# A change to a kernel

A Trainium2 kernel in raw Bass. Each change is traced through the code before it is run; then its result is given, and at the end why.

## The inputs

From the reference program:

~~~python
kernel_name = 'mk_conv_seq_d1_conv_nhwc128_r4_9134ee'
~~~

The reference program's inputs, by name, type and shape:

~~~text
x: float32 [8, 16, 128, 32]
L0_conv_g1: float32 [32]
L0_conv_b1: float32 [32]
L0_conv_qkv_w: float32 [32, 96]
L0_conv_qkv_b: float32 [96]
L0_conv_rpb: float32 [441, 4]
L0_conv_proj_w: float32 [32, 32]
L0_conv_proj_b: float32 [32]
L0_conv_g2: float32 [32]
L0_conv_b2: float32 [32]
L0_conv_fc1_w: float32 [32, 128]
L0_conv_fc1_b: float32 [128]
L0_conv_fc2_w: float32 [128, 32]
L0_conv_fc2_b: float32 [32]
~~~

## The kernel

This version passes the check below. Parts that the changes do not touch are left out, as marked.

~~~python
from contextlib import ExitStack
import concourse.bass as bass
from concourse import mybir
B, H, W, C = 8, 16, 128, 32
HEADS, HD = 4, 8
WH, WW, SHIFT = 4, 32, 2
TOK = WH * WW
GW = W // WW
NG = H // WH
WPI = GW * NG
F = 4 * C
IMG = WPI * C
SCALE = HD ** -0.5
EPS = 1e-5
SLOT_PARTS = ((0, 0, 0, 1, 2, 1), (2, 1, 0, 0, 0, 1))
HIGH, MID, LOW = 0, 1, 2
AUX = 6
NBUF = 3
ROW = GW * 2 * NG * TOK
PAIRS = B * WPI // 2
PPI = WPI // 2
GROUPS = PAIRS // 2
OCTETS = PAIRS // 4
LEAD = 4
AV_LAG = 2
NPROB = 4
_WIDTHS = dict(g1=1, b1=1, qkb=1, qks=1, colscale=128, wqk=128, ident=128, id3=32,
# ... lines 28 to 32 left out
NPCOL = _at
PSPLIT = PCOL["g2"][0]
def swin_kernel(nc, x, params, rel_i_in, rel_j_in, aux_in, scratch, rel_scratch, out):
    fp32, bf16 = mybir.dt.float32, mybir.dt.bfloat16
    ALU, ACT, AX = mybir.AluOpType, mybir.ActivationFunctionType, mybir.AxisListType
    with ExitStack() as ctx:
        def sb(name, shape, dt=fp32):
            return ctx.enter_context(nc.sbuf_tensor(name, shape, dt))
        def sem(name):
            return ctx.enter_context(nc.semaphore(name))
        def two(name):
            return [sem(name + "0"), sem(name + "1")]
        X = sb("X", [128, B * IMG])
        par = sb("par", [128, NPCOL])
        def P(name):
            lo, hi = PCOL[name]
            return par[:, lo:hi]
        rel_i = sb("rel_i", [128, 2, 2, TOK], bf16)
        rel_j = sb("rel_j", [128, GW, 2, 2, TOK], bf16)
# ... lines 52 to 94 left out
        def psum(name, cols):
            return ctx.enter_context(nc.psum_tensor(name, [128, cols], fp32))
        ps1, ps2, pq = psum("ps1", 1024), psum("ps2", 1024), psum("pq", 1024)
        pav, pch = psum("pav", 512), psum("pch", 512)
        Q0, Q1 = pq[:, 0:512], pq[:, 512:1024]
        FC1 = (ps1, pq, ps2)
        def first_home(j):
            return ps2 if j in (1, 3) else ps1
        def mlp_home(m, lo):
            return (pav, pch)[m % 2] if m < B - 1 else (Q1 if lo else Q0)
        d_x = [sem(f"d_x{b}") for b in range(B)]
        d_par, d_reli, d_relj = two("d_par"), sem("d_reli"), sem("d_relj")
# ... lines 107 to 119 left out
                                                   sem("pb_ready"))
        ident_ready, reli_ready = sem("ident_ready"), sem("reli_ready")
        relj_hi, relj_rest, relj_mid, relj_low = sem("relj_hi"), sem("relj_rest"), sem("relj_mid"), sem("relj_low")
        sum_done, mean_done, xc_done, sq_done = two("sum_done"), two("mean_done"), two("xc_done"), two("sq_done")
        vsum_done, var_done, rstd_done, yn_done = two("vsum_done"), two("var_done"), two("rstd_done"), two("yn_done")
        yTp_done = two("yTp_done")
        yT_done, yT2_done, xpb_done, xmb_done = sem("yT_done"), sem("yT2_done"), sem("xpb_done"), sem("xmb_done")
        qk_done, hi_done, rest_done = sem("qk_done"), sem("hi_done"), sem("rest_done")
        mid_done, lo_done, vp_done, va_done = sem("mid_done"), sem("lo_done"), sem("vp_done"), sem("va_done")
        s1_done, max_done, mT_done = sem("s1_done"), sem("max_done"), sem("mT_done")
        mhi_done, mmid_done = sem("mhi_done"), sem("mmid_done")
        s2_done, exp_done, av_done = sem("s2_done"), sem("exp_done"), sem("av_done")
        oT_done, otok_done, rec_done, on_done = sem("oT_done"), sem("otok_done"), sem("rec_done"), sem("on_done")
        onTp_done, onT_done, proj_done, x2_done = (sem("onTp_done"), sem("onT_done"), sem("proj_done"),
                                                   sem("x2_done"))
        fc1_done, gelu_done, fc2_done = sem("fc1_done"), sem("gelu_done"), sem("fc2_done")
        mtok_done, res_done, xT_done = sem("mtok_done"), sem("res_done"), sem("xT_done")
        rel_raw, rel_rest = prob[:, 2, 0:512], prob[:, 3, 0:512]
        block = ctx.enter_context(nc.Block())
        def after(eng, s, count):
            if count > 0:
                eng.wait_ge(s, count)
        def first_norm(n):
            return (1, 0) if n == 1 else (0, max(n - 1, 0))
        def second_norm(m):
            return 1, m + 1
        def img(b):
            return X[:, b * IMG:(b + 1) * IMG]
        def per_window(t):
            return t.rearrange("p (n c) -> p n c", c=C)
        def slot(n, i):
            return i if n == 0 else 1 - i
        def low_parts(n, i):
            return 2 * n + i if n else 1
        def gather_first(eng, part, qk):
            eng.wait_ge(d_scr[part], 16)
            eng.wait_ge((zero_q, zero_k)[qk][0], 1)
            for s in range(6):
                if SLOT_PARTS[qk][s] == part:
                    dst = (q_rows, k_rows)[qk][s:128:8, 0, :].rearrange("p (a n) -> p a n", n=512)
                    src = scratch[0, part].rearrange("u a k e n -> k e (u a) n")[qk]
                    eng.dma_start(dst[:, 4:8], src[:, 4:8]).then_inc(d_first, 16)
        def window_rows(P_, hh, wi):
            at = ((P_ % PPI // 2 * 2 + hh) * NG + 2 * (P_ % 2) + wi) * TOK
            return slice(at, at + TOK)
        def gathered(n):
            return 16 * (13 * (n // NBUF) + (12 if n % NBUF else 0))
        def gather(eng, n, part, qk):
            eng.wait_ge(d_scr[part], 16 * (n + 1))
            if n >= NBUF:
                eng.wait_ge(s2_done, PPI * (n - NBUF + 1))
            else:
                eng.wait_ge((zero_q, zero_k)[qk][n], 1)
            for s in range(6):
                if SLOT_PARTS[qk][s] == part:
                    dst = (q_rows, k_rows)[qk][s:128:8, n % NBUF, :].rearrange("p (a n) -> p a n", n=512)
                    src = scratch[n % 2, part].rearrange("u a k e n -> k e (u a) n")[qk]
                    eng.dma_start(dst, src).then_inc(d_qk[n % NBUF], 16)
        FIRST = -LEAD
        @block.sync
        def _(sp):
            sp.dma_start(img(0), x[:, 0:IMG]).then_inc(d_x[0], 16)
            sp.dma_start(img(1), x[:, IMG:2 * IMG]).then_inc(d_x[1], 16)
            sp.dma_start(par[:, PSPLIT:], params[:, PSPLIT:]).then_inc(d_par[1], 16)
            sp.dma_start(prob[:, 2, 0:512], rel_j_in).then_inc(d_relraw, 16)
            sp.dma_start(img(2), x[:, 2 * IMG:3 * IMG]).then_inc(d_x[2], 16)
            sp.dma_start(prob[:, 0, 0:512], rel_i_in).then_inc(d_reli, 16)
            sp.dma_start(aux_first[:].bitcast(fp32),
                         aux_in.rearrange("k j n -> (k j) n")[:, 0:ROW // 4].rearrange("r (a n) -> a r n", n=256)) \
                .then_inc(d_aux_first, 16)
            def aux_rows(i):
                lo = 0 if i else ROW // 2
                sp.wait_ge(zero_q[i], 1)
                sp.dma_start(q_rows[AUX:128:8, i, lo:].bitcast(fp32), aux_in[0, :, lo // 2:]).then_inc(d_aux[i], 16)
                sp.wait_ge(zero_k[i], 1)
                sp.dma_start(k_rows[AUX:128:8, i, lo:].bitcast(fp32), aux_in[1, :, lo // 2:]).then_inc(d_aux[i], 16)
            for i in range(2):
                aux_rows(i)
            sp.dma_start(img(3), x[:, 3 * IMG:4 * IMG]).then_inc(d_x[3], 16)
            for part in range(3):
                sp.wait_ge((relj_hi, relj_mid, relj_low)[part], 1)
                sp.dma_start(rel_scratch[part].rearrange("j c n -> c j n"), rel_parts[:, part, :]).then_inc(d_relscr, 16)
            def scatter(n, part):
                if n > 2:
                    sp.wait_ge(d_qk[(n - 2) % NBUF], gathered(n - 2))
                if n == 2:
                    sp.wait_ge(d_first, 192)
                sp.wait_ge((hi_done, mid_done, lo_done)[part], low_parts(n, 1) if part == LOW else 2 * n + 2)
                sp.dma_start(scratch[n % 2, part].rearrange("u a k e n -> (a k e) u n"),
                             parts[:, n % 2, part, :, :]).then_inc(d_scr[part], 16)
            def clear_max(n):
                sp.wait_ge(s2_done, PPI * (n - NBUF + 1))
                dst = q_rows[AUX:128:32, n % NBUF, :].bitcast(fp32)
                sp.dma_start(dst, aux_in[0, 0:1, :].to_broadcast([4, ROW // 2])).then_inc(d_qk[n % NBUF], 16)
            def send_max(k):
                b, wx = k // GW, k % GW
                for at, t, done in ((AUX, m_hi, mhi_done), (AUX + 32, m_mid, mmid_done)):
                    sp.wait_ge(done, k + 1)
                    sp.dma_start(q_rows[at:128:64, b % NBUF, wx * 1024:(wx + 1) * 1024],
                                 t[:, k % 2, :]).then_inc(d_m[k % 2], 16)
            def scatter_first(part):
                sp.wait_ge((hi_done, mid_done, lo_done)[part], low_parts(0, 1) if part == LOW else 2)
                sp.dma_start(scratch[0, part, 1].rearrange("a k e n -> (a k e) n"),
                             parts[:, 0, part, 1, :]).then_inc(d_scr[part], 16)
            scatter_first(HIGH)
            sp.wait_ge(d_relscr, 48)
            sp.dma_start(rel_j[0:96].rearrange("p c e h n -> p (c e h n)"),
                         rel_scratch.rearrange("a j c n -> (a j) (c n)")).then_inc(d_relj, 16)
            scatter_first(MID)
            gather_first(sp, HIGH, 0)
            scatter_first(LOW)
            gather_first(sp, HIGH, 1)
            gather_first(sp, LOW, 0)
            gather_first(sp, LOW, 1)
            for p in range(FIRST, PAIRS):
                b, s = p // PPI, p % PPI
                n = b + 2
                if p % 2 == 0 and 0 <= (p + 2) // 2 < GROUPS:
                    send_max((p + 2) // 2)
                if s == 0 and 2 <= b + 1 < B:
                    gather(sp, b + 1, LOW, 0)
                    gather(sp, b + 1, LOW, 1)
                if p == -2:
                    scatter(1, HIGH)
                    scatter(1, MID)
                    gather(sp, 1, HIGH, 0)
                if p == 0:
                    scatter(1, LOW)
                    gather(sp, 1, HIGH, 1)
                    gather(sp, 1, MID, 0)
                    gather(sp, 1, LOW, 0)
                    gather(sp, 1, LOW, 1)
                if p == 3:
                    aux_rows(2)
                if s == (1 if b else 3) and b + 4 < B:
                    sp.dma_start(img(b + 4), x[:, (b + 4) * IMG:(b + 5) * IMG]).then_inc(d_x[b + 4], 16)
                if 2 <= n < B:
                    if s == 3 and n >= NBUF:
                        clear_max(n)
                    if s == 4:
                        scatter(n, HIGH)
                    if s == 5:
                        scatter(n, MID)
                        gather(sp, n, HIGH, 0)
                    if s == 6:
                        scatter(n, LOW)
                        gather(sp, n, HIGH, 1)
                    if s == 7:
                        gather(sp, n, MID, 0)
                        gather(sp, n, MID, 1)
            for m in range(B - 1):
                sp.wait_ge(res_done, m + 1)
                sp.dma_start(out[:, m * IMG:(m + 1) * IMG], res[:, m % 2, :]).then_inc(d_out[m % 2], 16)
            for half in range(2):
                sp.wait_ge(res_done, B + half)
                sp.dma_start(out[:, (B - 1) * IMG + 256 * half:(B - 1) * IMG + 256 * (half + 1)],
                             res[:, 1, 256 * half:256 * (half + 1)]).then_inc(d_out[1], 16)
            sp.wait_ge(d_out[0], 16 * (B // 2))
            sp.wait_ge(d_out[1], 16 * (B // 2 + 1))
        @block.gpsimd
        def _(pool):
            pool.memset(sel[:].rearrange("p k s n -> p (k s n)").bitcast(fp32), 0.0).then_inc(sel_zero, 1)
            pool.memset(q_rows[:, 0, ROW // 2:].bitcast(fp32), 0.0).then_inc(zero_q[0], 1)
            pool.memset(neghalf[:], -0.5).then_inc(half_ready, 1)
            def values_home(i):
                pool.memset(va[:, i], 0.0).then_inc(va_ready, 1)
                pool.wait_ge(va_ready, 2 * i + 1)
                pool.memset(va[:, i, 16:].rearrange("p (n c) -> p n c", c=32)[:, :, HD:HD + 1],
                            1.0).then_inc(va_ready, 1)
            values_home(0)
            pool.wait_ge(half_ready, 1)
            pool.wait_ge(sel_zero, 1)
            pool.wait_ge(d_par[0], 16)
            for qk in range(2):
                lo = PCOL["id3"][0] + 16 * qk
                for part in range(4):
                    at = [i for i in range(7) if (SLOT_PARTS[qk] + (3,))[i] == part]
                    step = at[1] - at[0] if len(at) > 1 else 1
                    dst = sel[:, qk, part, :].rearrange("p (j s) -> p j s", s=8)[:, :, at[0]:at[-1] + 1:step]
                    pool.tensor_copy(dst, par[:, lo:lo + 16].unsqueeze(2).to_broadcast([128, 16, len(at)])) \
                        .then_inc(sel_ready, 1)
            def mean_of(t):
                i, seq = t
                pool.wait_ge(sum_done[i], seq + 1)
                after(pool, xc_done[i], seq)
                pool.tensor_scalar(mean[:, i, :], ssum[:, i, :], 1.0 / C, None, ALU.mult).then_inc(mean_done[i], 1)
            def variance_of(t):
                i, seq = t
                pool.wait_ge(vsum_done[i], seq + 1)
                after(pool, rstd_done[i], seq)
                pool.tensor_scalar(var[:, i, :], vsum[:, i, :], 1.0 / C, EPS, ALU.mult, ALU.add).then_inc(var_done[i], 1)
            def center(t, n):
                i, seq = t
                pool.wait_ge(mean_done[i], seq + 1)
                after(pool, yn_done[i], seq)
                pool.tensor_tensor(per_window(xc[:, i, :]), per_window(img(n)),
                                   mean[:, i, :].unsqueeze(2).to_broadcast([128, WPI, C]),
                                   ALU.subtract).then_inc(xc_done[i], 1)
            def power(t):
                i, seq = t
                pool.wait_ge(var_done[i], seq + 1)
                after(pool, yn_done[i], seq)
                pool.tensor_tensor(rstd[:, i, :], var[:, i, :], neghalf[:], ALU.pow).then_inc(rstd_done[i], 1)
            def scale(t):
                i, seq = t
                pool.wait_ge(rstd_done[i], seq + 1)
                pool.wait_ge(xc_done[i], seq + 1)
                if i == 1 and seq:
                    after(pool, yT2_done, seq - 1)
                else:
                    after(pool, yTp_done[i], seq)
                pool.tensor_tensor(per_window(yn[:, i, :]), per_window(xc[:, i, :]),
                                   rstd[:, i, :].unsqueeze(2).to_broadcast([128, WPI, C]),
                                   ALU.mult).then_inc(yn_done[i], 1)
            def low_part(n, i):
                pool.wait_ge(mid_done, 2 * n + i + 1)
                after(pool, d_scr[LOW], 16 * (n - 1))
                u = slot(n, i)
                pool.tensor_tensor(parts[:, n % 2, LOW, u, :], rest[:, u, :], parts[:, n % 2, MID, u, :],
                                   ALU.subtract).then_inc(lo_done, 1)
            def square(t):
                i, seq = t
                pool.wait_ge(xc_done[i], seq + 1)
                pool.wait_ge(vsum_done[i], seq)
                pool.tensor_tensor(sq[:, i, :], xc[:, i, :], xc[:, i, :], ALU.mult).then_inc(sq_done[i], 1)
            def add_proj_bias(b):
                pool.wait_ge(pb_ready, 1)
                pool.wait_ge(xc_done[first_norm(b)[0]], first_norm(b)[1] + 1)
                pool.tensor_tensor(per_window(img(b)), per_window(img(b)),
                                   pb[:].unsqueeze(1).to_broadcast([128, WPI, C]), ALU.add).then_inc(xpb_done, 1)
            def add_mlp_bias(m):
                pool.wait_ge(xc_done[1], m + 2)
                pool.tensor_tensor(per_window(img(m)), per_window(img(m)),
                                   P("fc2b").unsqueeze(1).to_broadcast([128, WPI, C]), ALU.add).then_inc(xmb_done, 1)
# ... lines 354 to 365 left out
            for p in range(0, PAIRS + 1):
                b, s = p // PPI, p % PPI
                n = b + 2
                if s == 0 and 0 <= b - 2 < B - 2:
# ... lines 370 to 399 left out
        def _(dve):
            dve.memset(zero[:], 0.0).then_inc(zero_ready, 1)
            dve.memset(k_rows[:, 0, ROW // 2:].bitcast(fp32), 0.0).then_inc(zero_k[0], 1)
            def sums(t, n):
                i, seq = t
                after(dve, xc_done[i], seq)
                dve.tensor_reduce(ssum[:, i, :], per_window(img(n)), AX.X, ALU.add).then_inc(sum_done[i], 1)
            def means(t, n):
                i, seq = t
                sums(t, n)
                dve.wait_ge(sum_done[i], seq + 1)
                dve.tensor_scalar(mean[:, i, :], ssum[:, i, :], 1.0 / C, None, ALU.mult).then_inc(mean_done[i], 1)
            def square_sums(t):
                i, seq = t
                dve.wait_ge(sq_done[i], seq + 1)
                after(dve, rstd_done[i], seq)
                dve.tensor_reduce(vsum[:, i, :], per_window(sq[:, i, :]), AX.X, ALU.add).then_inc(vsum_done[i], 1)
            def variances(t):
                i, seq = t
                square_sums(t)
                dve.wait_ge(vsum_done[i], seq + 1)
                dve.tensor_scalar(var[:, i, :], vsum[:, i, :], 1.0 / C, EPS, ALU.mult, ALU.add).then_inc(var_done[i], 1)
            def center(t, n):
                i, seq = t
                dve.wait_ge(mean_done[i], seq + 1)
                after(dve, yn_done[i], seq)
                dve.tensor_tensor(per_window(xc[:, i, :]), per_window(img(n)),
                                  mean[:, i, :].unsqueeze(2).to_broadcast([128, WPI, C]),
                                  ALU.subtract).then_inc(xc_done[i], 1)
            def scale(t):
                i, seq = t
                if i == 1 and seq:
                    after(dve, yT2_done, seq - 1)
                dve.wait_ge(rstd_done[i], seq + 1)
                dve.tensor_tensor(per_window(yn[:, i, :]), per_window(xc[:, i, :]),
                                  rstd[:, i, :].unsqueeze(2).to_broadcast([128, WPI, C]),
                                  ALU.mult).then_inc(yn_done[i], 1)
            def remainder(n, i, src):
                if n > 1:
                    dve.wait_ge(lo_done, low_parts(n - 1, i))
                elif n == 1:
                    dve.wait_ge((lo_done, lo_first)[i], 1)
                dve.wait_ge(hi_done, 2 * n + i + 1)
                u = slot(n, i)
                dve.scalar_tensor_tensor(rest[:, u, :], src, qk_bias[:], parts[:, n % 2, HIGH, u, :],
                                         ALU.add, ALU.subtract).then_inc(rest_done, 1)
            def row_max(j):
                k = j // 2
                if j % 2 == 0:
                    after(dve, mT_done, k - 1)
                dve.wait_ge(s1_done, j + 1)
                dst = negm[:, k % 2].rearrange("p (a g) -> p a g", g=NG)[:, :, 2 * (j % 2):2 * (j % 2) + 2]
                dve.tensor_reduce(dst, first_home(j)[:].rearrange("p (a u n) -> p a u n", u=2, n=TOK), AX.X, ALU.max,
                                  negate=True).then_inc(max_done, 1)
            def middle_max(k):
                dve.wait_ge(mhi_done, k + 1)
                after(dve, d_m[k % 2], 32 * (k // 2))
                dve.tensor_tensor(m_mid[:, k % 2, :], Q1[0:16, 0:TOK], m_hi[:, k % 2, :],
                                  ALU.subtract).then_inc(mmid_done, 1)
            def normalize(q):
                dve.wait_ge(otok_done, q + 1)
                o = pch[:].rearrange("p (n c) -> p n c", c=16)
                after(dve, on_done, q)
                dve.reciprocal(rec[:].unsqueeze(2), o[:, :, HD:HD + 1]).then_inc(rec_done, 1)
                dve.wait_ge(rec_done, q + 1)
                dve.tensor_tensor(onorm[:].rearrange("p (n d) -> p n d", d=HD), o[:, :, 0:HD],
                                  rec[:].unsqueeze(2).to_broadcast([128, 32, HD]), ALU.mult).then_inc(on_done, 1)
            def add_attention(q):
                dve.wait_ge(proj_done, q + 1)
                dve.wait_ge(xpb_done, q // 2 + 1)
                xs = img(q // 2).rearrange("p (g t c) -> p t g c", g=NG, t=GW)[:, 2 * (q % 2):2 * (q % 2) + 2]
                dve.tensor_tensor(xs, xs, pch[:, 0:256].rearrange("p (t g c) -> p t g c", t=2, g=NG),
                                  ALU.add).then_inc(x2_done, 1)
            def mlp_tokens(m, lo=0, hi=512):
                dve.wait_ge(fc2_done, m + 1 + lo // 256)
                after(dve, res_done, m)
                dve.transpose(m_tok[:, lo:hi], mlp_home(m, lo)[:, lo:hi]).then_inc(mtok_done, 1)
            def add_residual(m, lo=0, hi=512):
                dve.wait_ge(mtok_done, m + 1 + lo // 256)
                dve.wait_ge(xmb_done, m + 1)
                after(dve, d_out[m % 2], 16 * (m // 2))
                dve.tensor_tensor(res[:, m % 2, lo:hi], m_tok[:, lo:hi], img(m)[:, lo:hi], ALU.add).then_inc(res_done, 1)
            def channels_second(m):
                i, seq = second_norm(m)
                dve.wait_ge(yn_done[i], seq + 1)
                dve.transpose(yT2[:, m, :], yn[:, i, :]).then_inc(yT2_done, 1)
            def square(t):
                i, seq = t
                dve.wait_ge(xc_done[i], seq + 1)
                after(dve, vsum_done[i], seq)
                dve.tensor_tensor(sq[:, i, :], xc[:, i, :], xc[:, i, :], ALU.mult).then_inc(sq_done[i], 1)
# ... lines 491 to 495 left out
            dve.wait_ge(w_ready, 1)
            dve.tensor_scalar(wqk[:], wqk_c[:], P("g1"), None, ALU.mult).then_inc(w_ready, 1)
            variances(first_norm(0))
            dve.wait_ge(d_x[1], 16)
# ... lines 500 to 509 left out
            dve.tensor_copy(b1wide[:], P("b1").to_broadcast([128, 128])).then_inc(w_ready, 1)
            dve.tensor_scalar(wv[:], P("wv"), P("g1"), None, ALU.mult).then_inc(w_ready, 1)
            dve.tensor_scalar(w1[:], P("w1"), P("g2"), None, ALU.mult).then_inc(w_ready, 1)
            dve.wait_ge(d_x[2], 16)
            means(first_norm(2), 2)
            dve.wait_ge(relj_mid, 1)
            dve.tensor_tensor(rel_parts[:, LOW, :], rel_rest, rel_parts[:, MID, :], ALU.subtract).then_inc(relj_low, 1)
            scale(first_norm(1))
            dve.wait_ge(b_ready, 1)
            remainder(0, 0, pch[:])
            remainder(0, 1, pav[:])
            dve.wait_ge(b_ps, 2)
            dve.tensor_scalar(v_bias[:], Q0[:, 0:128], P("vb"), None, ALU.add).then_inc(b_ready, 1)
            dve.wait_ge(mid_done, 1)
            dve.wait_ge(rest_done, 1)
            dve.tensor_tensor(parts[:, 0, LOW, 0, :], rest[:, 0, :], parts[:, 0, MID, 0, :], ALU.subtract) \
                .then_inc(lo_first, 1)
            dve.tensor_tensor(f_bias[:], Q0[:, 128:129], P("fc1b"), ALU.add).then_inc(b_ready, 1)
            dve.wait_ge(pb_ps, 1)
            dve.tensor_tensor(pb[:], Q0[:, 256:256 + C], P("pb"), ALU.add).then_inc(pb_ready, 1)
            dve.wait_ge(sel_done, 1)
            dve.tensor_copy(k_rows[:, 0, 0:1024], ps2[:]).then_inc(k_first, 1)
            dve.wait_ge(sel_done, 2)
            dve.tensor_copy(k_rows[:, 0, 1024:1536], pch[:]).then_inc(k_first, 1)
            row_max(0)
            row_max(1)
            variances(first_norm(2))
            middle_max(0)
            row_max(2)
            row_max(3)
            remainder(1, 0, pav[:])
            remainder(1, 1, pch[:])
            def copy_oT(q):
                dve.wait_ge(av_done, 4 * q + 4)
                dve.wait_ge(otok_done, q)
                dve.tensor_copy(oT[:], pav[:]).then_inc(oT_done, 1)
            def copy_onT(q):
                dve.wait_ge(onTp_done, q + 1)
                dve.wait_ge(proj_done, q)
                dve.tensor_copy(onT[:], pch[:, 0:256]).then_inc(onT_done, 1)
            for p in range(PAIRS):
                b, s = p // PPI, p % PPI
                n = b + 2
                if p % 4 == 0 and 0 <= (p - 8) // 4 < OCTETS:
                    add_attention((p - 8) // 4)
                if s == 0 and 3 <= b + 3 < B:
                    dve.wait_ge(d_x[b + 3], 16)
                    sums(first_norm(b + 3), b + 3)
                if p % 4 == 2 and 0 <= (p - 6) // 4 < OCTETS:
                    normalize((p - 6) // 4)
                if p >= 0 and n < B and s in (1, 3):
                    remainder(n, s // 2, (Q1, Q0)[s // 2])
                if s == 6 and 0 <= b - 2 < B - 2:
                    channels_second(b - 2)
                if s == 4 and 0 <= b - 1 < B - 2:
                    dve.wait_ge(x2_done, 2 * b)
                    sums(second_norm(b - 1), b - 1)
                if s == 5 and 3 <= b + 3 < B:
                    square_sums(first_norm(b + 3))
                if s == 7 and 0 <= b - 1 < B - 2:
                    square_sums(second_norm(b - 1))
                if s == 7 and b == B - 1:
                    scale(second_norm(b - 1))
                if p % 2 == 0 and 0 <= (p + 2) // 2 < GROUPS:
                    middle_max((p + 2) // 2)
                if 0 <= p < PAIRS - LEAD:
                    row_max(p + LEAD)
                if s == 4 and b == B - 1:
                    dve.wait_ge(x2_done, 2 * b)
                    means(second_norm(b - 1), b - 1)
                    center(second_norm(b - 1), b - 1)
                    square(second_norm(b - 1))
                    variances(second_norm(b - 1))
            add_attention(OCTETS - 2)
            channels_second(B - 2)
            copy_oT(OCTETS - 1)
            normalize(OCTETS - 1)
            copy_onT(OCTETS - 1)
            mlp_tokens(0)
            add_attention(OCTETS - 1)
            dve.wait_ge(x2_done, OCTETS)
            means(second_norm(B - 1), B - 1)
            center(second_norm(B - 1), B - 1)
            add_residual(0)
            mlp_tokens(1)
            variances(second_norm(B - 1))
            add_residual(1)
            for m in range(2, B - 1):
                mlp_tokens(m)
                add_residual(m)
                if m == B - 5:
                    channels_second(B - 1)
                if m == B - 3:
                    dve.wait_ge(xmb_done, B)
                    dve.transpose(xT[:], img(B - 1)).then_inc(xT_done, 1)
            after(dve, d_out[(B - 1) % 2], 16 * ((B - 1) // 2))
            for half in range(2):
                lo, hi = 256 * half, 256 * (half + 1)
                dve.wait_ge(fc2_done, B + half)
                dve.transpose(res[:, (B - 1) % 2, lo:hi], mlp_home(B - 1, lo)[:, lo:hi]).then_inc(res_done, 1)
        @block.scalar
        def _(act):
            def square(t):
                i, seq = t
                act.wait_ge(xc_done[i], seq + 1)
                after(act, vsum_done[i], seq)
                act.activation(sq[:, i, :], xc[:, i, :], ACT.Square).then_inc(sq_done[i], 1)
            def copy_yT(n, src):
                i, seq = first_norm(n)
                act.wait_ge(yTp_done[i], seq + 1)
                after(act, vp_done, n - 1)
                act.activation(yT[:, n % 2, :], src, ACT.Copy).then_inc(yT_done, 1)
            def high_part(n, i, src):
                act.wait_ge(qk_done, n + 1)
                after(act, d_scr[HIGH], 16 * (n - 1))
                act.activation(parts[:, n % 2, HIGH, slot(n, i), :], src, ACT.Identity,
                               bias=qk_bias[:]).then_inc(hi_done, 1)
            def middle_part(n, i):
                act.wait_ge(rest_done, 2 * n + i + 1)
                after(act, d_scr[MID], 16 * (n - 1))
                act.activation(parts[:, n % 2, MID, slot(n, i), :], rest[:, slot(n, i), :], ACT.Copy).then_inc(mid_done, 1)
            def values(n):
                act.wait_ge(vp_done, n + 1)
                after(act, av_done, PPI * (n - 1))
                act.activation(va[:, n % 2, 16:].rearrange("p (n c) -> p n c", c=32)[:, :, 0:HD],
                               Q0.rearrange("p (n c) -> p n c", c=HD), ACT.Copy).then_inc(va_done, 1)
            def high_max(k):
                act.wait_ge(mT_done, k + 1)
                after(act, d_m[k % 2], 32 * (k // 2))
                act.activation(m_hi[:, k % 2, :], Q1[0:16, 0:TOK], ACT.Copy).then_inc(mhi_done, 1)
            def exponential(j):
                act.wait_ge(s2_done, j + 1)
                after(act, av_done, j - NPROB + 1)
                act.activation(prob[:, j % NPROB, :], ps2[:], ACT.Exp).then_inc(exp_done, 1)
            def gelu(m, half):
                act.wait_ge(fc1_done, 2 * m + half + 1)
                after(act, fc2_done, m - 1)
                act.activation(hT[m % 2][:, 1024 * half:1024 * (half + 1)], FC1[(2 * m + half) % 3][:], ACT.Gelu,
                               bias=f_bias[:]).then_inc(gelu_done, 1)
            act.dma_start(par[:, 0:PSPLIT], params[:, 0:PSPLIT]).then_inc(d_par[0], 16)
            act.wait_ge(zero_ready, 1)
            act.activation(k_rows[:, 1, :].bitcast(fp32), zero[:].to_broadcast([128, ROW // 2]),
                           ACT.Copy).then_inc(zero_k[1], 1)
            act.activation(q_rows[:, 1, :].bitcast(fp32), zero[:].to_broadcast([128, ROW // 2]),
                           ACT.Copy).then_inc(zero_q[1], 1)
            square(first_norm(0))
            act.wait_ge(d_par[0], 16)
            act.activation(ident_b[:], P("ident"), ACT.Copy).then_inc(ident_ready, 1)
            square(first_norm(1))
            act.wait_ge(d_par[1], 16)
            act.activation(id3_b[:], P("id3"), ACT.Copy).then_inc(ident_ready, 1)
            act.wait_ge(d_relraw, 16)
            act.activation(rel_parts[:, HIGH, :], rel_raw, ACT.Copy).then_inc(relj_hi, 1)
            copy_yT(0, Q0)
            act.wait_ge(relj_rest, 1)
            act.activation(rel_parts[:, MID, :], rel_rest, ACT.Copy).then_inc(relj_mid, 1)
            act.wait_ge(d_reli, 16)
            act.activation(rel_i[:].rearrange("p e h n -> p (e h n)"), prob[:, 0, 0:512],
                           ACT.Copy).then_inc(reli_ready, 1)
            act.wait_ge(b_ready, 1)
            high_part(0, 0, pch[:])
            high_part(0, 1, pav[:])
            middle_part(0, 0)
            copy_yT(1, Q1)
            middle_part(0, 1)
            act.wait_ge(sel_done, 1)
            act.activation(q_rows[:, 0, 0:1024], ps1[:], ACT.Copy).then_inc(q_first, 1)
            act.wait_ge(sel_done, 2)
            act.activation(k_rows[:, 0, 1536:2048], pav[:], ACT.Copy).then_inc(k_last, 1)
            act.activation(q_rows[:, 0, 1024:2048], pq[:], ACT.Copy).then_inc(q_first, 1)
            square(first_norm(2))
            gather_first(act, MID, 0)
            gather_first(act, MID, 1)
            for p in range(FIRST, PAIRS):
                b, s = p // PPI, p % PPI
                n = b + 2
                if p >= 0 and n < B:
                    if s == 0:
                        copy_yT(n, Q0)
                    if s == 1:
                        high_part(n, 0, Q1)
                    if s == 2:
                        high_part(n, 1, Q0)
                if p % 4 == 3 and 0 <= (p - 7) // 4 < OCTETS:
                    q = (p - 7) // 4
                    act.wait_ge(onTp_done, q + 1)
                    after(act, proj_done, q)
                    act.activation(onT[:], pch[:, 0:256], ACT.Copy).then_inc(onT_done, 1)
                if s == 5 and 1 <= b + 1 < B:
                    if b == 0:
                        act.wait_ge(va_ready, 4)
                    values(b + 1)
                if p % 4 == 1 and 0 <= (p - 5) // 4 < OCTETS:
                    q = (p - 5) // 4
                    act.wait_ge(av_done, 4 * q + 4)
                    after(act, otok_done, q)
                    act.activation(oT[:], pav[:], ACT.Copy).then_inc(oT_done, 1)
                if p % 2 == 0 and 0 <= (p + 2) // 2 < GROUPS:
                    high_max((p + 2) // 2)
                if 0 <= p < PAIRS:
                    exponential(p)
                if p == 0:
                    gather(act, 1, MID, 1)
                if p >= 0 and n < B and s in (1, 3):
                    middle_part(n, s // 2)
                if p == -1:
                    act.wait_ge(va_ready, 2)
                    values(0)
                    high_part(1, 0, pav[:])
                    high_part(1, 1, pch[:])
                    middle_part(1, 0)
                    middle_part(1, 1)
                if s == 3 and 3 <= b + 3 < B:
                    square(first_norm(b + 3))
                if s == 5 and 0 <= b - 1 < B - 2:
                    square(second_norm(b - 1))
            for m in range(B):
                gelu(m, 0)
                if m < B - 1:
                    gelu(m, 1)
            act.wait_ge(fc1_done, 2 * B)
            for lo in (0, 256):
                dst = hT[(B - 1) % 2][:, 1024:2048].rearrange("p (w n) -> p w n", n=512)[:, :, lo:lo + 256]
                src = FC1[(2 * B - 1) % 3][:].rearrange("p (w n) -> p w n", n=512)[:, :, lo:lo + 256]
                act.activation(dst, src, ACT.Gelu, bias=f_bias[:]).then_inc(gelu_done, 1)
        @block.tensor
        def _(pe):
            def transpose_first(n, dst):
                i, seq = first_norm(n)
                pe.wait_ge(yn_done[i], seq + 1)
                for g in range(NG):
                    mm = pe.transpose(dst[:, 128 * g:128 * (g + 1)], yn[:, i, 128 * g:128 * (g + 1)], P("ident"))
                mm.then_inc(yTp_done[i], 1)
            def project_qk(n, banks):
                pe.wait_ge(yT_done, n + 1)
                for u in range(2):
                    mm = pe.matmul(banks[u], wqk[64 * u:64 * (u + 1), :], yT[64 * u:64 * (u + 1), n % 2, :],
                                   start=True, stop=True)
                mm.then_inc(qk_done, 1)
            def project_v(n):
                for g in range(NG):
                    mm = pe.matmul(Q0[:, 128 * g:128 * (g + 1)], yT[:, n % 2, 128 * g:128 * (g + 1)], wv[:],
                                   start=True, stop=True)
                mm.then_inc(vp_done, 1)
            def transpose_max(k):
                pe.wait_ge(max_done, 2 * k + 2)
                if k:
                    pe.wait_ge(mmid_done, k)
                if k % 4 == 2 and 2 <= (k + 2) // 4 + 1 < B:
                    pe.wait_ge(rest_done, 2 * ((k + 2) // 4 + 1) + 1)
                else:
                    pe.wait_ge(yT_done, 2)
                pe.transpose(Q1[0:16, 0:TOK], negm[:, k % 2, :], P("ident")).then_inc(mT_done, 1)
            def bias_s1(j):
                home = first_home(j)
                if j < 2:
                    pe.wait_ge(q_first, 1)
                    pe.wait_ge(k_first, 1)
                elif j < LEAD:
                    after(pe, max_done, j - 1)
                else:
                    pe.wait_ge(max_done, j)
                for c in range(2):
                    for e in range(2):
                        pe.matmul(home[64 * c:64 * (c + 1), 512 * e:512 * (e + 1)],
                                  ident_b[64 * e:64 * (e + 1), 64 * e:64 * (e + 1)],
                                  rel_i[64 * e:64 * (e + 1), c].unsqueeze(2).to_broadcast([64, 2, 2, TOK]),
                                  start=True, stop=False)
            def scores_s1(j):
                b, home = j // PPI, first_home(j)
                if j == 2:
                    pe.wait_ge(q_first, 2)
                    pe.wait_ge(k_first, 2)
                    pe.wait_ge(k_last, 1)
                if j == 4:
                    pe.wait_ge(d_first, 192)
                if j == (0 if b else 4) + PPI * b and b < NBUF:
                    pe.wait_ge(d_aux[b], 32)
                if j % PPI == 0 and b:
                    pe.wait_ge(d_qk[b % NBUF], gathered(b))
                for hh in range(2):
                    for wi in range(2):
                        rows = window_rows(j, hh, wi)
                        at = 256 * hh + 128 * wi
                        for e in range(2):
                            mm = pe.matmul(home[:, 512 * e + at:512 * e + at + TOK],
                                           q_rows[64 * e:64 * e + 64, b % NBUF, rows],
                                           k_rows[64 * e:64 * e + 64, b % NBUF, rows],
                                           start=False, stop=hh == 1 and wi == 1)
                mm.then_inc(s1_done, 1)
            def bias_s2(j):
                if j == 0:
                    pe.wait_ge(max_done, LEAD)
                    pe.wait_ge(d_relj, 16)
                    pe.wait_ge(ident_ready, 2)
                after(pe, exp_done, j)
                for e in range(2):
                    for c in range(GW):
                        pe.matmul(ps2[32 * c:32 * (c + 1), 512 * e:512 * (e + 1)], id3_b[0:96, :],
                                  rel_j[0:96, c, e].unsqueeze(2).to_broadcast([96, 2, 2, TOK]),
                                  start=True, stop=False)
            def scores_s2(j):
                b, k = j // PPI, j // 2
                if j % 2 == 0:
                    pe.wait_ge(d_m[k % 2], 32 * (k // 2 + 1))
# ... lines 815 to 824 left out
            def weighted_values(j):
                b = j // PPI
                if j % PPI == 0:
                    pe.wait_ge(va_done, b + 1)
                if j % 4 == 0:
                    after(pe, oT_done, j // 4)
                if j == 0:
                    pe.wait_ge(rest_done, 4)
                pe.wait_ge(exp_done, j + 1)
                for wi in range(2):
                    g, wx = 2 * (j % 2) + wi, j % PPI // 2
                    for h in range(HEADS):
                        at = 16 * (1 - wi) + ((g * GW + wx) * HEADS + h) * 32
                        src = (h % 2) * 512 + (h // 2) * 256 + wi * 128
                        mm = pe.matmul(pav[32 * h:32 * (h + 1), 128 * (j % 4):128 * (j % 4 + 1)],
                                       va[:, b % 2, at:at + 32], prob[:, j % NPROB, src:src + 128],
                                       start=wi == 0, stop=wi == 1)
                mm.then_inc(av_done, 1)
            def fc1(m):
                pe.wait_ge(yT2_done, m + 1)
                if m == 0:
                    pe.wait_ge(max_done, PAIRS)
                    pe.wait_ge(mmid_done, GROUPS)
                    pe.wait_ge(va_done, B)
                else:
                    pe.wait_ge(gelu_done, 2 * m - 1)
                if m == 1:
# ... lines 852 to 858 left out
            def fc2_last():
                pe.wait_ge(xT_done, 1)
                for lo in (0, 256):
                    pe.matmul(mlp_home(B - 1, lo)[:, lo:lo + 256], P("ident"), xT[:, lo:lo + 256], start=True, stop=False)
                for half in range(2):
                    lo, hi = 256 * half, 256 * (half + 1)
                    pe.wait_ge(gelu_done, 2 * B + half)
                    for wx in range(GW):
                        mm = pe.matmul(mlp_home(B - 1, lo)[32 * wx:32 * (wx + 1), lo:hi], P("w2"),
                                       hT[(B - 1) % 2][:, 512 * wx + lo:512 * wx + hi], start=False, stop=True)
                    mm.then_inc(fc2_done, 1)
            def fc2(m):
                pe.wait_ge(gelu_done, 2 * m + (2 if m < B - 1 else 0))
                if m == 0:
                    pe.wait_ge(oT_done, OCTETS)
# ... lines 874 to 877 left out
                if m == B - 1:
                    return fc2_last()
                parts_of = ((0, 512),) if m < B - 1 else ((0, 256), (256, 512))
                for lo, hi in parts_of:
                    for wx in range(GW):
# ... lines 883 to 888 left out
            def keep_busy(count, home):
                for _ in range(count):
                    pe.matmul(home, P("ident"), P("ident"), start=True, stop=True)
            def select_rows(blocks, homes, spare=0):
                for part in (3, HIGH, MID, LOW):
# ... lines 894 to 898 left out
                    for qk in range(2):
                        for i, a in enumerate(blocks):
                            rows = slice(32 * a, 32 * a + 32)
                            src = aux_first[rows, :] if part == 3 else parts[rows, 0, part, 0, :]
                            mm = pe.matmul(homes[qk][i], sel[rows, qk, part, :], src, start=part == 3, stop=part == LOW)
                mm.then_inc(sel_done, 1)
            keep_busy(10, ps2[:, 0:128])
            transpose_first(0, Q0)
            keep_busy(2, Q1[:, 0:128])
            pe.wait_ge(w_ready, 2)
            project_qk(0, (pch[:], pav[:]))
            pe.wait_ge(w_ready, 4)
            pe.wait_ge(b_ready, 1)
            pe.wait_ge(yT_done, 1)
            pe.matmul(Q0[:, 0:128], P("wv"), b1wide[:], start=True, stop=True)
            pe.matmul(Q0[:, 128:129], P("w1")[0:32, :], P("b2")[0:32, :], start=True, stop=True).then_inc(b_ps, 1)
            transpose_first(1, Q1)
            pe.wait_ge(sel_ready, 8)
            pe.wait_ge(d_aux_first, 16)
            select_rows((0, 1), ((ps1[:, 0:512], ps1[:, 512:1024]), (ps2[:, 0:512], ps2[:, 512:1024])), spare=1)
            pe.wait_ge(b_ready, 3)
            pe.matmul(Q0[:, 256:256 + C], v_bias[:], P("wpb"), start=True, stop=True).then_inc(pb_ps, 1)
            keep_busy(2, Q1[:, 0:128])
            pe.wait_ge(pb_ready, 1)
            pe.wait_ge(yT_done, 2)
            pe.wait_ge(hi_done, 2)
            pe.wait_ge(rest_done, 2)
            select_rows((2, 3), ((Q0, Q1), (pch[:], pav[:])))
            pe.wait_ge(reli_ready, 1)
            pe.wait_ge(ident_ready, 1)
            def tokens_first(q):
                pe.wait_ge(oT_done, q + 1)
                after(pe, x2_done, q)
                for u in range(4):
                    mm = pe.transpose(pch[:, 128 * u:128 * (u + 1)], oT[:, 128 * u:128 * (u + 1)], P("ident"))
                mm.then_inc(otok_done, 1)
            def channels_first(q):
                pe.wait_ge(on_done, q + 1)
                for t in range(2):
                    mm = pe.transpose(pch[:, 128 * t:128 * (t + 1)], onorm[:, 128 * t:128 * (t + 1)], P("ident"))
                mm.then_inc(onTp_done, 1)
            def project_out(q):
                pe.wait_ge(onT_done, q + 1)
                for t in range(2):
                    mm = pe.matmul(pch[:, 128 * t:128 * (t + 1)], onT[:, 128 * t:128 * (t + 1)], P("wp"),
                                   start=True, stop=True)
                mm.then_inc(proj_done, 1)
            for p in range(FIRST, PAIRS):
                b, s = p // PPI, p % PPI
                n = b + 2
                if p % 4 == 3 and 0 <= (p - 7) // 4 < OCTETS:
                    channels_first((p - 7) // 4)
                if p % 4 == 0 and 0 <= (p - 8) // 4 < OCTETS:
                    project_out((p - 8) // 4)
                if p >= 0 and n < B:
                    if s == 0 and b:
                        pe.wait_ge(va_done, n - 1)
                        transpose_first(n, Q0)
                    if s == 1:
                        pe.wait_ge(mmid_done, (p - 1 + 2) // 2 + 1)
                        project_qk(n, (Q0, Q1))
                if p % 4 == 2 and 0 <= (p - 6) // 4 < OCTETS:
                    tokens_first((p - 6) // 4)
                if s == 5 and 1 <= b + 1 < B:
                    if n < B:
                        pe.wait_ge(rest_done, 2 * n + 2)
                    project_v(b + 1)
                if p < 0:
                    bias_s1(p + LEAD)
                    scores_s1(p + LEAD)
                if p == -3:
                    pe.wait_ge(q_first, 2)
                    keep_busy(3, Q0[:, 0:128])
                if p == -1:
                    project_v(0)
                if 0 <= p - AV_LAG < PAIRS:
                    weighted_values(p - AV_LAG)
                if 0 <= p < PAIRS:
                    bias_s2(p)
                if p % 2 == 0 and 0 <= (p + 2) // 2 < GROUPS:
                    transpose_max((p + 2) // 2)
                if p == -2:
                    pe.wait_ge(k_first, 2)
                    pe.wait_ge(k_last, 1)
                    project_qk(1, (pch[:], pav[:]))
                if 0 <= p < PAIRS - LEAD:
                    bias_s1(p + LEAD)
                if p == 0:
                    pe.wait_ge(va_done, n - 1)
                    transpose_first(n, Q0)
                if 0 <= p < PAIRS:
                    scores_s2(p)
                if 0 <= p < PAIRS - LEAD:
                    scores_s1(p + LEAD)
                if p == PAIRS - 2:
                    fc1(0)
            project_out(OCTETS - 2)
            weighted_values(PAIRS - 2)
            weighted_values(PAIRS - 1)
            tokens_first(OCTETS - 1)
            fc1(1)
            channels_first(OCTETS - 1)
            fc2(0)
            project_out(OCTETS - 1)
            fc1(2)
            fc2(1)
            for m in range(3, B):
                fc1(m)
                fc2(m - 1)
            fc2(B - 1)
def _to_tokens(x):
    import numpy as np
    x = np.roll(x, (-SHIFT, -SHIFT), axis=(1, 2))
    x = x.reshape(B, NG, WH, GW, WW, C).transpose(2, 4, 0, 1, 3, 5)
    return np.ascontiguousarray(x.reshape(TOK, B * IMG))
def _from_tokens(y):
    import numpy as np
    y = y.reshape(WH, WW, B, NG, GW, C).transpose(2, 3, 0, 4, 1, 5).reshape(B, H, W, C)
    return np.ascontiguousarray(np.roll(y, (SHIFT, SHIFT), axis=(1, 2)))
def _pack(p):
    import numpy as np
    a = np.zeros((128, NPCOL), np.float32)
    def put(name, v):
        lo, hi = PCOL[name]
        a[:, lo:hi] = v
    def part(name):
        lo, hi = PCOL[name]
        return a[:, lo:hi]
    for n, k in (("g1", "g1"), ("b1", "b1"), ("g2", "g2"), ("b2", "b2")):
        put(n, np.tile(p[k], GW)[:, None])
    put("fc1b", p["fc1_b"][:, None])
    scale = np.tile(np.repeat([SCALE, 1.0], 16), 4).astype(np.float32)
    put("qks", scale[:, None])
    put("colscale", scale[None, :])
    put("vb", np.tile(p["qkv_b"][2 * C:], GW)[:, None])
    put("pb", p["proj_b"][None, :])
    put("fc2b", p["fc2_b"][None, :])
    put("ident", np.eye(128, dtype=np.float32))
    put("w1", np.tile(p["fc1_w"], (GW, 1)))
    put("w2", p["fc2_w"])
    put("id3", np.tile(np.eye(32, dtype=np.float32), (4, 1)))
# ... lines 1040 to 1051 left out
    for gp in range(2):
        for h in range(HEADS):
            for wi in range(2):
                at, g = 64 * gp + 16 * h + 8 * wi, 2 * gp + wi
                wp[at:at + HD, C * g:C * (g + 1)] = p["proj_w"][HD * h:HD * (h + 1)]
    return a
def _rel(rpb):
    import numpy as np
    t = rpb.T.reshape(2, 2, 2 * WH - 1, 2 * WW - 1)
    y, xx = np.divmod(np.arange(TOK), WW)
    dy, dx = y[:, None] - y[None, :] + WH - 1, xx[:, None] - xx[None, :] + WW - 1
    full = t[:, :, dy, dx]
    by_i = full.transpose(1, 2, 0, 3).reshape(2, 2, 64, 2, TOK).transpose(0, 2, 1, 3, 4)
    by_j = full.transpose(3, 1, 0, 2)
    return [np.ascontiguousarray(by_i.reshape(TOK, 512)), np.ascontiguousarray(by_j.reshape(TOK, 512))]
def _aux():
    import numpy as np
# ... lines 1069 to 1072 left out
    for wx in range(GW):
        for g in range(NG):
            region = 2 * (below & (g == NG - 1)) + (right & (wx == GW - 1))
            for e in range(2):
                k[8 * e, wx, :, g] = 1.0
                k[8 * e + 4, wx, :, g] = 1.0
                for i, d in enumerate((1, 2, 3, 5)):
                    q[8 * e + d, wx, :, g] = (region == i)[None, :]
                    k[8 * e + d, wx, :, g] = -100.0 * (region != i)[None, :]
    both = np.stack([q, k]).reshape(2, 16, ROW)
    bits = both.view(np.uint32) >> 16
    packed = bits[..., 0::2] | (bits[..., 1::2] << 16)
    return np.ascontiguousarray(packed.astype(np.uint32)).view(np.float32)
def kernel(**inputs):
    import numpy as np
# ... lines 1088 to 1093 left out
    ins = [nc.dram_tensor(k, v.shape, mybir.dt.float32, kind="ExternalInput").ap() for k, v in arrays.items()]
    scratch = nc.dram_tensor("slots", (2, 3, 2, 4, 2, 16, 512), mybir.dt.bfloat16, kind="Internal").ap()
    out = nc.dram_tensor("y_tok", (TOK, B * IMG), mybir.dt.float32, kind="ExternalOutput").ap()
    rel_scratch = nc.dram_tensor("bias_parts", (3, 32, GW, 512), mybir.dt.bfloat16, kind="Internal").ap()
    swin_kernel(nc, *ins, scratch, rel_scratch, out)
    r = run_bass_kernel_spmd(nc, [arrays], core_ids=[0])
    return _from_tokens(r.results[0]["y_tok"])
~~~

## The check

Each version is built for the chip and then run in the instruction-level simulator with its race detector on. The run must end, and the outputs must be finite and agree with the reference within bounds. A version can fail by a data race, a semaphore race, a deadlock, NaN or inf, wrong values, a read of memory that it has not written, or a refusal by the build. The simulator fills memory that was never written with NaN and refuses most reads of bytes that still belong to an earlier tile.

## Change 1, to the kernel above

~~~diff
--- before.py
+++ after.py
@@ -176,6 +176,13 @@
                     src = scratch[n % 2, part].rearrange("u a k e n -> k e (u a) n")[qk]
                     eng.dma_start(dst, src).then_inc(d_qk[n % NBUF], 16)
         FIRST = -LEAD
+        def max_group(p):
+            if p == FIRST + 2:
+                return 0
+            if p < 0 or p % PPI not in (0, 3, 5, 7):
+                return None
+            k = p // 2 + 1 if p % PPI == 0 else (p + 1) // 2
+            return k if k < GROUPS else None
         @block.sync
         def _(sp):
             sp.dma_start(img(0), x[:, 0:IMG]).then_inc(d_x[0], 16)
@@ -234,8 +241,8 @@
             for p in range(FIRST, PAIRS):
                 b, s = p // PPI, p % PPI
                 n = b + 2
-                if p % 2 == 0 and 0 <= (p + 2) // 2 < GROUPS:
-                    send_max((p + 2) // 2)
+                if max_group(p) is not None:
+                    send_max(max_group(p))
                 if s == 0 and 2 <= b + 1 < B:
                     gather(sp, b + 1, LOW, 0)
                     gather(sp, b + 1, LOW, 1)
@@ -570,8 +577,8 @@
                     square_sums(second_norm(b - 1))
                 if s == 7 and b == B - 1:
                     scale(second_norm(b - 1))
-                if p % 2 == 0 and 0 <= (p + 2) // 2 < GROUPS:
-                    middle_max((p + 2) // 2)
+                if max_group(p) is not None:
+                    middle_max(max_group(p))
                 if 0 <= p < PAIRS - LEAD:
                     row_max(p + LEAD)
                 if s == 4 and b == B - 1:
@@ -704,8 +711,8 @@
                     act.wait_ge(av_done, 4 * q + 4)
                     after(act, otok_done, q)
                     act.activation(oT[:], pav[:], ACT.Copy).then_inc(oT_done, 1)
-                if p % 2 == 0 and 0 <= (p + 2) // 2 < GROUPS:
-                    high_max((p + 2) // 2)
+                if max_group(p) is not None:
+                    high_max(max_group(p))
                 if 0 <= p < PAIRS:
                     exponential(p)
                 if p == 0:
@@ -963,6 +970,8 @@
                     if n < B:
                         pe.wait_ge(rest_done, 2 * n + 2)
                     project_v(b + 1)
+                if p % 2 == 1 and max_group(p) is not None:
+                    transpose_max(max_group(p))
                 if p < 0:
                     bias_s1(p + LEAD)
                     scores_s1(p + LEAD)
@@ -975,8 +984,8 @@
                     weighted_values(p - AV_LAG)
                 if 0 <= p < PAIRS:
                     bias_s2(p)
-                if p % 2 == 0 and 0 <= (p + 2) // 2 < GROUPS:
-                    transpose_max((p + 2) // 2)
+                if p % PPI == 0 or p == -2:
+                    transpose_max(max_group(p))
                 if p == -2:
                     pe.wait_ge(k_first, 2)
                     pe.wait_ge(k_last, 1)
~~~

### Trace

**Step 1. The hunks.**
- H1 adds `max_group(p)`, a host-side map from step to group k.
- H2 (sync) changes when `send_max` runs. It touches `m_hi`, `m_mid`, aux rows of `q_rows`, and `d_m`.
- H3 (vector) changes when `middle_max` runs. It reads Q1 and `m_hi`, writes `m_mid`, and increments `mmid_done`.
- H4 (scalar) changes when `high_max` runs. It reads Q1, writes `m_hi`, and increments `mhi_done`.
- H5 (tensor) adds `transpose_max` at odd steps, before `weighted_values` and `bias_s2`. It reads `negm` and writes Q1[0:16, 0:128].
- H6 (tensor) keeps the old place only for p % 8 == 0 and p == -2.

**Step 2. The map.** WPI = 16, PPI = 8, PAIRS = 64, GROUPS = 32. The old steps were p=-2→0, 0→1, 2→2, 4→3, 6→4, 8→5. The new ones are -2→0, 0→1, 3→2, 5→3, 7→4, 8→5, 11→6, 13→7, 15→8, 16→9. The end runs 56→29, 59→30, 61→31, and 63→32, which becomes None. Every k from 0 to 31 occurs once, in ascending order. The vector loop starts at 0 with `middle_max(0)` called ahead of it, so group 0 is not doubled.

**Step 3. Do the tensor conditions cover the same set?** Odd steps emit k=2,3,4,6,7,8,... and multiples of 8 emit 1,5,9,...,29; p=-2 emits 0. For p=-3 and p=-1 the function returns None. `transpose_max(None)` is never reached, since p=56 gives 29 < 32. All four queues carry the same list.

**Step 4. Q1 against `project_qk`.** `project_qk(n, (Q0, Q1))` at s=1 waits `mmid_done` for `(p - 1 + 2) // 2 + 1`. At p=1 that is 2 (groups 0, 1), at p=9 it is 6 (groups 0..5), at p=41 it is 22 (0..21). The new map has issued exactly those groups by p=0, 8 and 40, so the count is neither early nor unreachable. Keeping the step at s=0 is what preserves this.

**Step 5. Can `transpose_max(2)` overwrite the projection in Q1?** It now runs at p=3. For k=2, `k % 4 == 2` gives `rest_done` ≥ 2*2+1 = 5, which is `remainder(2, 0)` reading Q1. That call itself waits `hi_done` ≥ 5, the scalar read of Q1. For k=22 the wait is 15, n=7, at p=43. For k=26 and 30 there is no projection left to protect. Between groups, `mmid_done` ≥ k covers the vector read, which follows `mhi_done`. Bank Q1 is never read during the write.

**Step 6. `negm` reuse.** `row_max(2k)` waits `mT_done` ≥ k-1. On vector at p=4, `row_max(8)` needs 3, and group 2 is transposed at p=3. At p=6, 4 is needed (group 3, p=5); at p=8, 5 (group 4, p=7); at p=10, 6 (group 5, p=8). Each is issued earlier, so the wait is both sufficient and satisfiable.

**Step 7. Does the transpose at p=3 hang?** It needs `max_done` 6 (`row_max(5)`, vector p=1), `mmid_done` 2 (vector p=0) and `rest_done` 5 (vector p=1). All depend on tensor work up to p=1. Scalar `high_max(2)` then precedes `exponential(3)`, and vector `middle_max(2)` precedes `row_max(7)`. Neither feeds the transpose.

**Step 8. p=5, with the oT copy.** Scalar at p=5 runs `values(1)`, then the oT copy waiting `av_done` 4, then `high_max(3)`. Tensor runs `project_v(1)`, `transpose_max(3)`, then `weighted_values(3)`, which gives `av_done` 4. The transpose needs `max_done` 8 and `mmid_done` 3, both from vector p=3. It does not need the oT copy, so no cycle forms.

**Step 9. p=7 and p=8.** At p=7 `channels_first(0)` precedes the transpose, so scalar's onT copy can finish before `high_max(4)`. The transpose needs `max_done` 10 and `mmid_done` 4, both from vector p=5. At p=8, k=5 needs `mmid_done` 5 and `max_done` 12, both from vector p=7. `row_max(11)` follows `middle_max(4)` there, which waits only for p=7's transpose. `bias_s2(8)` ahead needs `exp_done` 8 from scalar p=7. Vector's `add_attention(0)` needs `project_out(0)`, early in tensor p=8. All resolve.

**Step 10. Is the maximum delivered in time?** `scores_s2(4)` at p=4 waits `d_m[0]` ≥ 64, that is send(2), issued by sync at p=3. `scores_s2(6)` uses send(3) at p=5, `scores_s2(8)` send(4) at p=7, and `scores_s2(10)` send(5) at p=8. At the end, send(30) at p=59 and send(31) at p=61 serve pairs 60 and 62.

**Step 11. New neighbours on sync.** send(4) now follows the s=6 work: `scatter(2, LOW)` waiting `lo_done` ≥ 5, then `gather(2, HIGH, 1)`. The low part waits `mid_done` 6, from scalar p=3. For later images the gather waits `s2_done` ≥ 8(n-2) = 8b, already finished pairs. The position of `low_part` in the gpsimd loop is left out; the printed waits show nothing needing a pair from the next image. send at s=3 now precedes `clear_max(n)`, which waits for `s2_done` 8b and touches another buffer.

**Step 12. `d_m`, `m_hi`, `m_mid`.** `high_max(k)` waits `d_m[k % 2]` ≥ 32*(k//2), so both earlier sends of that parity have landed: k=4 needs 64 from sends 0 and 2. Two sends of one parity are never mixed. The Trainium skill's DMA page warns that a shared semaphore can fill from a later transfer's early increments; here the later send cannot start before the earlier full count.

**Step 13. Aux rows against first-pass scores.** send(k) writes columns `wx * 1024` of image k//4. The pairs reading them with zero aux rows are 2k and 2k+1, both finished before `max_done` 2k+2. The chain through `mT_done` and `mhi_done` orders the write after them.

**Step 14. The tail.** Vector's `middle_max(31)` now sits at p=61, after the p=60 norm block. That block waits `x2_done` 14, given by `add_attention(13)` at the head of p=60, and gpsimd results of the previous norm (`yn_done[1]` 7, `rstd_done[1]` 7), whose inputs come from p≤55. No printed input needs group 31. `fc1(0)` at p=62 waits `mmid_done` 32 and `max_done` 64 before writing pq, so Q1 is free.

**Step 15. Legality.** No operand, shape or allocation changes; the transpose, copies and DMAs keep their forms. No wait was removed with the old calls, as every wait is inside the moved functions.

**Step 16. Weighing.** The riskiest new access is the transpose into Q1 at p=3, 11, ..., after a projection; `pe.wait_ge(rest_done, 2 * ((k + 2) // 4 + 1) + 1)` closes it, and the `mmid_done` count before `project_qk` closes the other direction. The remaining doubt is a cycle through the unseen gpsimd schedule at sync's s=6 to s=7 or vector's p=60. The forecast is that the version passes.

Verdict before the run: it passes the check (chance of passing: 90 in 100).

### Result

The version passed the check. It also gave the right result on a Trainium2 chip.

## Why change 1 passed

A near version failed with a data race:

~~~text
PsumBankConflict: PSUM bank conflict (core 0): PE WRITE(pch) and the earlier Activation READ(pch) both use PSUM bank 7, partitions 0-31, and nothing orders them: the earlier instruction is Activation instruction #28 and engine PE is only synchronized with Activation instructions through #25.
Prior Instruction I-1517 : ACT Activation wait:S[qk_done]>=2 out=[dt.bfloat16@parts_set+3072:[[6144, 128], [1, 512]]] in=[dt.float32@pch_set:[[512, 128], [1, 512]], dt.float32@qk_bias_set:[[1, 128], [1, 1]], 1, 0] func=ActivationFunctionType.Identity  update:S[hi_done]++1
[cut]
~~~

From that version to this one:

~~~diff
--- before.py
+++ after.py
@@ -987,4 +987,5 @@
                 if p % PPI == 0 or p == -2:
                     transpose_max(max_group(p))
+                if p == -2:
                     pe.wait_ge(k_first, 2)
                     pe.wait_ge(k_last, 1)
~~~

The easiest place to break is the edited condition in the tensor queue. `if p % PPI == 0 or p == -2:` holds at p = 0, 8, up to 56 as well as at p = -2, and directly below it stands start-up work meant for one step. The separate line `if p == -2:` keeps the `k_first` and `k_last` waits and `project_qk(1, (pch[:], pav[:]))` to that step.

The near version lacks that line, so at p = 0 the projection is issued again. `project_qk` waits only `yT_done` ≥ 2, which is already met. Its write to `pch` meets the scalar read in the message: `qk_done` ≥ 2 and output offset 3072 (image 1, HIGH, slot 0) identify `high_part(1, 1, pch[:])`. The message states the deciding rule: PE is synchronized only through Activation #25, and the read is #28. That p = 0 is the step that collides is likely, since the PE instruction is not printed.

With the guard, the next PE write to `pch` is `tokens_first(0)` at p = 6. It waits `oT_done` ≥ 1, from a scalar copy queued after that read. The moved transposes are held separately by the `rest_done` wait in `transpose_max` and by the `mmid_done` count before `project_qk` at s = 1.

The trace in hindsight. The forecast was right. Steps 4 to 6 decided it for the moved groups: the counts for Q1 and `negm` recount correctly.

Step 9 is false in "which waits only for p=7's transpose". `middle_max(4)` waits `mhi_done` ≥ 5 and also `d_m[0]` ≥ 64, from sends 0 and 2. Those sends do not need group 4, so no cycle follows.

The trace did not examine the guard under the new condition, the place where the near version broke.

The result settles the doubts of step 16: no cycle arose through the left-out gpsimd steps at sync's s=6 to s=7 or at vector's p=60. Steps 11 and 14 leaned partly on those left-out lines.

To carry over. When a condition that holds at several loop steps is rewritten just above start-up work, check that this work keeps its own guard; otherwise a repeated PSUM write may meet a read that no wait orders before it.
